# A change to a kernel

A Trainium2 kernel in raw Bass. Each change is traced through the code before it is run; then its result is given, and at the end why.

## The inputs

The reference program's inputs, by name, type and shape:

~~~text
x: float32 [8, 128, 512]
ctx_4096: float32 [8, 128, 512]
mask_BxSxS2_bk0: bool [8, 128, 128]
L0_xattn_position_bias: float32 [32, 128, 128]
L0_xattn_ln_weight: float32 [512]
L0_xattn_w_q: float32 [4096, 512]
L0_xattn_w_k: float32 [4096, 512]
L0_xattn_w_v: float32 [4096, 512]
L0_xattn_w_out: float32 [512, 4096]
L0_ffn_weight: float32 [512, 512]
L0_ffn_bias: float32 [512]
L0_ffn_gate_w: float32 [8, 512]
L0_ffn_in_channel_scale: float32 [8, 512]
L0_ffn_out_channel_scale: float32 [8, 512]
~~~

## The kernel

This version passes the check below. Parts that the changes do not touch are left out, as marked.

~~~python
from contextlib import ExitStack
import concourse.bass as bass
from concourse import mybir
F32 = mybir.dt.float32
F32R = mybir.dt.float32r
BF16 = mybir.dt.bfloat16
ALU = mybir.AluOpType
ACT = mybir.ActivationFunctionType
AX = mybir.AxisListType
P = 128
B = 8
D = 512
DC = D // P
NH = 32
HALF = B // 2
# ... lines 16 to 20 left out
E = 8
EPS = 1e-5
STACK = 64
# ... lines 24 to 28 left out
SLOT = {1: 0, 6: 1, 2: 2, 5: 3, 7: 4, 4: 5, 3: 6}
PART = {1: 0, 6: 1, 2: 1, 5: 2, 7: 2, 4: 3, 3: 3}
PARTS = (slice(0, 1), slice(1, 3), slice(3, 5), slice(5, 7))
# ... lines 32 to 47 left out
SPLIT = NH - 4
UNITS = [(h, half) for h in range(SPLIT) for half in range(2)] + [(h, half) for half in range(2) for h in range(SPLIT, NH)]
# ... lines 50 to 52 left out
def schedule():
    at = {group: n for n, group in enumerate(GROUPS)}
# ... lines 55 to 136 left out
    steps = [("WARM",), ("WS", 0), *[("WX", 0, part) for part in range(4)], ("WL", 1, 0), ("WL", 1, 1), ("VL", 0), ("WS", 1),
# ... lines 138 to 148 left out
        for slot in range(7):
# ... lines 150 to 154 left out
    def slot(j, early, middle, late, extra=(), copy_first=False):
        nxt = [("S", j + 1)] if j + 1 < len(UNITS) else []
        exps = [("EXP", j + 1)] if j + 1 < len(UNITS) else []
        norm = [("N", j + 1)] if j + 1 < len(UNITS) else []
        bias = [("BM", j + 2)] if j + 2 < len(UNITS) else []
        load = []
        if 1 <= bias_of(j + 2) < len(BIASES) - 2 and bias_of(j + 2) != bias_of(j + 3):
            load = [("BL", bias_of(j + 2) + 2)]
        if copy_first:
            return [*nxt, *early, ("T", j), *exps, *bias, *load, *middle, *norm, *extra, ("PV", j), *late]
        return [*nxt, *exps, *early, *bias, *load, ("T", j), *middle, *norm, *extra, ("PV", j), *late]
    def swift(j, early, middle, late):
        return slot(j, early, middle, late, copy_first=True)
    def outs(p, *which):
        return [("OUT", p, b) for b in which]
    q = at[QUERIES[0]]
    for p in range(SPLIT // 2):
        j = 4 * p
        n = q + p + 2
        prod = {i: product(n, i) for i in SLOT}
        m = NPAIR + p + 2
        load, sums = [], []
        if n + 1 < len(GROUPS):
            load = [("WL", m + 1, 0), ("WL", m + 1, 1)]
            sums = [("WS", m + 1), ("WX", m + 1, 0)]
        if p == 0:
            first = q + 1
            steps += slot(j, product(first, 7) + prod[1], product(first, 3), [], [("WX", m, 2)])
            steps += slot(j + 1, prod[6] + product(first, 4), prod[2], [("WO", p)], [("WX", m, 3)])
        else:
            o = p - 1
# ... lines 186 to 209 stand in the diff
    group_at = {group: n for n, group in enumerate(GROUPS)}
    def count(*kinds):
        found = [step for step in steps if step[0] in kinds]
        assert len(set(found)) == len(found)
        return {step: n + 1 for n, step in enumerate(found)}
# ... lines 215 to 218 left out
    nth_out = {step[1:]: n for step, n in count("OUT").items()}
# ... lines 220 to 223 left out
    for kind in ("S", "EXP", "N", "T", "PV", "BM"):
        assert [step[1] for step in count(kind)] == list(range(len(UNITS)))
    unit_at = {unit: j for j, unit in enumerate(UNITS)}
    with ExitStack() as ctx:
# ... lines 228 to 231 left out
        def sem(name):
            return ctx.enter_context(nc.semaphore(name))
# ... lines 234 to 244 left out
        stats, mean_var = sb("stats", [P, B, 6], F32), sb("mean_var", [P, B, 2], F32)
        var_eps, std, rstd = sb("var_eps", [P, B], F32), sb("std", [P, B], F32), sb("rstd", [P, B], F32)
# ... lines 247 to 249 left out
        logit_neg_max = sb("logit_neg_max", [P, B], F32)
# ... lines 251 to 258 left out
        k_first, v_first = sb("k_first", [P, 2, B * P], F32), sb("v_first", [P, B, 2 * P], F32)
        probs, probs_t = sb("probs", [P, 2, HALF, P], F32), sb("probs_t", [P, 2, HALF * P], F32)
        k_second, v_second = sb("k_second", [P, 2, B * P], F32), sb("v_second", [P, B, 2 * P], F32)
        o_hi, o_lo = sb("o_hi", [P, 2, B * P], F32R), sb("o_lo", [P, 2, B * P], F32R)
        wo_raw = sb("wo_raw", [P, 2, D], F32)
        wo_hi, wo_lo = sb("wo_hi", [P, 2, D], F32R), sb("wo_lo", [P, 2, D], F32R)
        ffn_bias_bc = sb("ffn_bias_bc", [P, D], F32)
        scales_raw = sb("scales_raw", [STACK, 2, D], F32)
        routing = sb("routing", [P, B, STACK], F32)
        gate_sb, exps = sb("gate_sb", [P, DC, E], F32), sb("exps", [P, B, E], F32)
        gap = sb("gap", [P, 12 * 256 - 3 * D - B * STACK - DC * E - B * E], F32)
        bias_mask = sb("bias_mask", [P, 2, HALF, P], F32)
        acc = sb("acc", [P, B, D], F32)
        k_tiles, v_tiles = [k_first, k_second], [v_first, v_second]
# ... lines 273 to 275 left out
        mask_words = early[:, 6, 0:B * P // 4].bitcast(mybir.dt.uint32)
        mask_u8 = early[:, 6, 0:B * P // 4].bitcast(mybir.dt.uint8).rearrange("p (b k) -> p b k", k=P)
        scaled_hi = x_hi[:, 0:4].rearrange("p b c t -> p b (c t)")
        scaled_lo = x_lo[:, 0:4].rearrange("p b c t -> p b (c t)")
        sign_w = x_hi[:, 4:6].rearrange("p b c t -> p (b c) t")
# ... lines 281 to 291 stand in the diff
        t_bank, o_bank = bank("t"), bank("o")
        x_bank = [t_bank, o_bank]
        d_w, d_big, d_ctx = [sem("d_w0"), sem("d_w1")], sem("d_big"), [sem(f"d_ctx{n}") for n in range(4)]
        d_save = [sem(f"d_save{n}") for n in range(3)]
        d_x, d_lnw, d_mask = [sem(f"d_x{n}") for n in range(4)], sem("d_lnw"), sem("d_mask")
        d_acc = sem("d_acc")
        d_k, d_v = [sem("d_k0"), sem("d_k1")], [sem("d_v0"), sem("d_v1")]
        d_bias, d_wo = [sem("d_bias0"), sem("d_bias1")], sem("d_wo")
        d_ffn_w, d_ffn_small, d_out = sem("d_ffn_w"), sem("d_ffn_small"), sem("d_out")
        pe_warm, pe_prod, pe_x, pe_s, pe_t = [sem(n) for n in ("pe_warm", "pe_prod", "pe_x", "pe_s", "pe_t")]
        pe_pv, pe_out, pe_nt, pe_gate, pe_rt = [sem(n) for n in ("pe_pv", "pe_out", "pe_nt", "pe_gate", "pe_rt")]
        pe_scale, pe_ffn, pe_os = sem("pe_scale"), sem("pe_ffn"), sem("pe_os")
        a_read, a_whi, a_vhi, a_chi, a_xhi = sem("a_read"), sem("a_whi"), sem("a_vhi"), sem("a_chi"), sem("a_xhi")
# ... lines 305 to 321 stand in the diff
        def attention_tiles(p, half):
            if p == SPLIT // 2 + 1 and half == 0:
                return x_hi[:, 0:2, 1], x_lo[:, 0:2, 1]
            if p == SPLIT // 2 and half == 1:
                return x_hi[:, 2:4, 1], x_lo[:, 2:4, 1]
            return o_hi[:, :, half * HT:(half + 1) * HT], o_lo[:, :, half * HT:(half + 1) * HT]
        def output_tiles(p):
            if p == SPLIT // 2:
                return [tiles[:, 0:4].rearrange("p (k a) t -> p k (a t)", a=2) for tiles in (w_hi, w_lo)]
            if p == SPLIT // 2 + 1:
                return x_lo[:, 5], x_lo[:, 6]
# ... lines 333 to 342 stand in the diff
                    parts[step[0]](*step[1:])
        def banks_of(n):
            if n >= NKV + 2:
                return proj_bank
            return (proj_bank, out_bank, s_bank)[(n - NKV) % 3]
# ... lines 348 to 361 left out
            return part == 3 and m < NPAIR and m % 2 == 1
        def split_tiles(m, part):
            if own_tail(m, part):
                return tail_hi[:], tail_lo[:]
# ... lines 366 to 377 stand in the diff
            return max(unit_at[2 * p + k, half] for k in range(2) for half in range(2)) + 1
        CTX_SOURCE = {1: c_raw[:, 0], 2: c_raw[:, 1], 3: c_raw[:, 3], 7: c_sums[:, 0], 5: c_sums[:, 1], 6: c_raw[:, 2],
                      4: c_sums[:, 0]}
        X_SOURCE = {1: big_stage[:, 0], 2: big_stage[:, 1], 3: big_stage[:, 3], 7: big_stage[:, 5], 5: big_stage[:, 4],
# ... lines 382 to 386 left out
        def _(sp):
            def pair_weights(m, row):
# ... lines 389 to 394 left out
                elif m:
# ... lines 396 to 412 left out
            def save(n, name):
# ... lines 414 to 419 left out
                else:
                    pair, b = 2 * (2 * index[0] + i), j * HALF + index[1]
# ... lines 422 to 430 left out
            def x_load(i):
                if i >= HALF:
                    sp.wait_ge(v_hs, i - HALF + 1)
                sp.dma_start(x_tiles[:, i % HALF], x[i]).then_inc(d_x[i % HALF], 16)
# ... lines 435 to 451 left out
            def bias_load(i):
# ... lines 453 to 455 left out
            def output_weights(p):
                if p == 0:
                    sp.wait_ge(pe_prod, max(last_of(n) for n in range(NKV)))
                else:
                    sp.wait_ge(g_wo_lo, p)
                sp.dma_start(wo_raw[:], wo[p]).then_inc(d_wo, 16)
            def residual_load():
                sp.wait_ge(pe_x, B)
                for tiles in halves:
                    sp.dma_start(acc[:, tiles], x[tiles].rearrange("b t n -> t b n")).then_inc(d_acc, 16)
            def small_loads():
                sp.wait_ge(g_clear, 1)
                sp.dma_start(ffn_bias_bc[:], ffn_bias.rearrange("(a n) -> a n", a=1).to_broadcast([P, D])).then_inc(d_ffn_small, 16)
                for row in (0, E, 32):
                    sp.dma_start(scales_raw[row:row + E], scales).then_inc(d_ffn_small, 16)
                sp.dma_start(gate_sb[:], gate_t).then_inc(d_ffn_small, 16)
            def ffn_weights():
                for part in range(4):
                    sp.wait_ge(*low_done(2 * NPAIR - 1, part))
                sp.dma_start(ffn_raw, ffn_w).then_inc(d_ffn_w, 16)
            def store(i):
                if i < B - 1:
                    sp.wait_ge(g_res, i + 1)
                else:
# ... lines 480 to 486 stand in the diff
            pool.memset(ident[:], 0.0).then_inc(g_zero, 1)
            pool.wait_ge(g_zero, 1)
            pool.affine_select(out=ident[:], in_=ident[:], compare_op=ALU.not_equal, fill=1.0, base=0,
                               pattern=[[-1, P]], channel_multiplier=1).then_inc(g_ident, 1)
            def pair_sums(m):
                for row in range(2):
                    pool.wait_ge(d_w[row], 16 * (m + 1))
                pool.tensor_tensor(w_stage[:, 4], w_stage[:, 0], w_stage[:, 5], ALU.subtract).then_inc(g_wsum, 1)
                pool.wait_ge(g_wsum, 4 * m + 1)
                pool.tensor_tensor(w_stage[:, 1], w_stage[:, 6], w_stage[:, 4], ALU.subtract).then_inc(g_wsum, 1)
                pool.tensor_tensor(w_stage[:, 3], w_stage[:, 5], w_stage[:, 6], ALU.add).then_inc(g_wsum, 1)
                pool.wait_ge(g_wsum, 4 * m + 2)
                pool.tensor_tensor(w_stage[:, 7], w_stage[:, 2], w_stage[:, 1], ALU.subtract).then_inc(g_wsum, 1)
            def query_weights_low(m, part):
# ... lines 501 to 504 left out
                pool.tensor_tensor(lo, w_stage[:, STAGED[part]], hi.bitcast(F32), ALU.subtract).then_inc(g_wlo, 1)
            def bias_and_mask(j):
# ... lines 507 to 513 left out
                pool.tensor_tensor(bias_mask[:, j % 2], bias_raw[:, i % 2][:, None, :].to_broadcast([P, HALF, P]),
                                   mask_neg[:, halves[half], :], ALU.add).then_inc(g_bm, 1)
            def output_weights_low(p):
                hi, lo = output_tiles(p)
                pool.wait_ge(a_wo_hi, p + 1)
                pool.tensor_tensor(lo, wo_raw[:], hi.bitcast(F32), ALU.subtract).then_inc(g_wo_lo, 1)
            def clear():
                pool.wait_ge(pe_prod, max(last_of(n) for n in range(NKV)))
                pool.memset(scales_raw[:], 0.0).then_inc(g_clear, 1)
                pool.memset(routing[:], 0.0).then_inc(g_clear, 1)
# ... lines 524 to 539 stand in the diff
                pool.wait_ge(v_prod, i + 1)
# ... lines 541 to 547 stand in the diff
                act.wait_ge(pe_prod, nth_product[n, 1])
                if n >= 3 and n - 3 < NKV:
                    act.wait_ge(d_save[n % 3], 64 * (n // 3))
                elif n >= 3:
                    act.wait_ge(pe_s, last_score(n - 3 - NKV))
                act.activation(ring[:, n % 3, 0], banks_of(n)[0][:], ACT.Copy).then_inc(a_read, 1)
            def c11(n):
                act.wait_ge(pe_prod, nth_product[n, 2])
                act.activation(ring[:, n % 3, RESULT["C11"]], banks_of(n)[0][:], ACT.Copy).then_inc(a_read, 1)
            def weights_high(m, part):
# ... lines 558 to 569 left out
                act.activation(hi, w_stage[:, STAGED[part]], ACT.Copy).then_inc(a_whi, 1)
            def values_high(g, i):
# ... lines 572 to 577 left out
                if g:
                    act.wait_ge(pe_prod, nth_product[group_at["V", g - 1, HALF - 1], i])
                act.activation(v_hi[:, SLOT[i]], V_SOURCE[i], ACT.Copy).then_inc(a_vhi, 1)
            def ctx_high(i):
# ... lines 582 to 585 left out
                act.activation(c_hi[:, SLOT[i]], CTX_SOURCE[i], ACT.Copy).then_inc(a_chi, 1)
# ... lines 587 to 593 left out
            def x_transposed(i):
# ... lines 595 to 598 left out
                act.activation(big_stage[:, 2 * half:2 * half + 2, :, t * P:(t + 1) * P].rearrange("p b c t -> p (b c) t"),
                               x_bank[i % 2][:].rearrange("p (c t) -> p c t", c=DC), ACT.Copy).then_inc(a_xt, 1)
            def x_high(i):
# ... lines 602 to 605 left out
                act.wait_ge(pe_prod, nth_product[group_at["V", NVG - 1, HALF - 1], i])
                act.activation(x_hi[:, SLOT[i]], X_SOURCE[i], ACT.Copy).then_inc(a_xhi, 1)
            def exponentials(j):
                act.wait_ge(v_max, j + 1)
                for b in range(HALF):
                    col = j % 2 * HALF + b
                    last = act.activation(probs[:, j % 2, b, :], probs[:, j % 2, b, :], ACT.Exp,
                                          bias=neg_max[:, col:col + 1], accum_out=row_sum[:, col:col + 1])
                last.then_inc(a_exp, 1)
            def transposed(j):
# ... lines 616 to 618 left out
                act.activation(probs_t[:, j % 2, :], t_bank[:], ACT.Copy).then_inc(a_pt, 1)
            def out_high(j):
                h, half = UNITS[j]
                act.wait_ge(pe_pv, j + 1)
                before = {(SPLIT // 2 + 1, 1): SPLIT // 2 - 1}.get((h // 2, half), h // 2 - 1)
                if (h // 2, half) in ((SPLIT // 2 + 1, 0), (SPLIT // 2, 1)):
                    act.wait_ge(pe_prod, 7 * len(GROUPS))
                elif h >= 2:
                    act.wait_ge(pe_out, max(nth_out[before, half * HALF + b] for b in range(HALF)))
                act.activation(attention_tiles(h // 2, half)[0][:, h % 2], o_bank[:], ACT.Copy).then_inc(a_ohi, 1)
            def output_weights_high(p):
                act.wait_ge(d_wo, 16 * (p + 1))
                if p >= SPLIT // 2:
                    act.wait_ge(pe_prod, 7 * len(GROUPS))
                elif p:
                    act.wait_ge(pe_out, max(nth_out[p - 1, b] for b in range(B)))
                act.activation(output_tiles(p)[0], wo_raw[:], ACT.Copy).then_inc(a_wo_hi, 1)
            def ffn_root(half):
                root(std, var_eps, half, v_fvar)
            def signs(c):
                if c == 0:
                    act.wait_ge(d_ffn_w, 16)
# ... lines 641 to 664 stand in the diff
                act.wait_ge(pe_rt, p + 1)
                if p >= 2:
                    act.wait_ge(pe_scale, 2 * (p - 1))
                    act.wait_ge(pe_os, 2 * (p - 1))
                act.activation(routing_t[:, p % 2, :], s_bank[0][0:STACK, 0:2 * P], ACT.Copy).then_inc(a_rt, 1)
            def scaled_high(p):
                toks = slice(2 * p * P, 2 * (p + 1) * P)
                if p == 2:
                    act.wait_ge(pe_out, max(nth_out[SPLIT // 2, HALF + b] for b in range(HALF)))
# ... lines 674 to 689 stand in the diff
            chain = [0]
            def link(instruction):
                chain[0] += 1
                instruction.then_inc(v_chain, 1)
                dve.wait_ge(v_chain, chain[0])
# ... lines 695 to 712 left out
            def key_weights_low(m, part):
# ... lines 714 to 717 left out
                dve.tensor_tensor(lo, w_stage[:, STAGED[part]], hi.bitcast(F32), ALU.subtract).then_inc(v_wlo, 1)
            def values_low(g, i):
                dve.wait_ge(a_vhi, nth_value_split[g, i])
                dve.tensor_tensor(v_lo[:, SLOT[i]], V_SOURCE[i], v_hi[:, SLOT[i]].bitcast(F32), ALU.subtract).then_inc(v_vlo, 1)
            def value_sums(g):
# ... lines 723 to 727 left out
                dve.tensor_tensor(big_stage[:, 2], big_stage[:, 0], big_stage[:, 2], ALU.subtract).then_inc(v_vsum, 1)
                dve.wait_ge(v_vsum, 3 * g + 2)
                dve.tensor_tensor(big_stage[:, 5], big_stage[:, 3], big_stage[:, 2], ALU.subtract).then_inc(v_vsum, 1)
            def value_last_sum(g):
                dve.wait_ge(v_vlo, nth_value_split[g, 5])
                dve.wait_ge(v_vsum, 3 * g + 3)
                dve.tensor_tensor(big_stage[:, 4], big_stage[:, 1], big_stage[:, 5], ALU.subtract).then_inc(v_vs4, 1)
            def ctx_sum(name):
                if name == "T3":
                    dve.wait_ge(d_ctx[2], 16)
                    dve.wait_ge(d_ctx[3], 16)
                    dve.tensor_tensor(c_sums[:, 0], c_raw[:, 3], c_raw[:, 2], ALU.subtract).then_inc(v_csum, 1)
                elif name == "T1":
                    dve.wait_ge(d_ctx[0], 16)
                    dve.tensor_tensor(c_sums[:, 1], c_raw[:, 2], c_raw[:, 0], ALU.subtract).then_inc(v_csum, 1)
# ... lines 743 to 745 left out
                else:
# ... lines 747 to 749 left out
                    dve.tensor_tensor(c_sums[:, 0], c_raw[:, 1], c_raw[:, 2], ALU.subtract).then_inc(v_csum, 1)
            def ctx_low(i):
                dve.wait_ge(a_chi, nth_ctx_split[i])
                dve.tensor_tensor(c_lo[:, SLOT[i]], CTX_SOURCE[i], c_hi[:, SLOT[i]].bitcast(F32), ALU.subtract).then_inc(v_clo, 1)
            def x_sum(name):
                if name == "T3":
                    dve.wait_ge(a_xt, B)
                    dve.tensor_tensor(big_stage[:, 5], big_stage[:, 3], big_stage[:, 2], ALU.subtract).then_inc(v_xsum, 1)
                elif name == "T1":
                    dve.tensor_tensor(big_stage[:, 4], big_stage[:, 2], big_stage[:, 0], ALU.subtract).then_inc(v_xsum, 1)
# ... lines 760 to 766 left out
            def variances(half, ready):
                for i in range(B)[halves[half]]:
                    last = dve.bn_aggr(mean_var[:, i, :], stats[:, i, :])
                link(last)
                dve.tensor_scalar(var_eps[:, halves[half]], mean_var[:, halves[half], 1], EPS, None, ALU.add).then_inc(ready, 1)
            def input_statistics(half):
                for i in range(B)[halves[half]]:
                    dve.wait_ge(d_x[i % HALF], 16 * (half + 1))
                    last = dve.bn_stats(stats[:, i, :], x_tiles[:, i % HALF, :])
# ... lines 776 to 784 left out
            def rms_reciprocals(half):
                dve.wait_ge(a_sqrt, ROOTS["rms", half])
                tiles = halves[half]
                dve.tensor_scalar(res_scale[:, tiles], rstd[:, tiles], 1.0, None, ALU.add).then_inc(v_res, 1)
                dve.scalar_tensor_tensor(out=res_shift[:, tiles], in0=mean_var[:, tiles, 0], scalar=-1.0, in1=rstd[:, tiles],
                                         op0=ALU.mult, op1=ALU.mult).then_inc(v_res, 1)
# ... lines 791 to 793 left out
            def normed(i):
                if i:
                    dve.wait_ge(v_h, i)
                dve.tensor_scalar(hs_tile, x_tiles[:, i % HALF, :], mean_var[:, i, 0:1], rstd[:, i:i + 1],
                                  ALU.subtract, ALU.mult).then_inc(v_hs, 1)
# ... lines 799 to 803 left out
                dve.scalar_tensor_tensor(out=h_tiles[:, i % 2, :], in0=hs_tile, scalar=rrms[:, i:i + 1],
                                         in1=lnw_bc, op0=ALU.mult, op1=ALU.mult).then_inc(v_h, 1)
            def x_low(i):
                dve.wait_ge(a_xhi, nth_x_split[i])
                dve.tensor_tensor(x_lo[:, SLOT[i]], X_SOURCE[i], x_hi[:, SLOT[i]].bitcast(F32), ALU.subtract).then_inc(v_xlo, 1)
            def residual(i):
                dve.wait_ge(d_acc, 16 * (i // HALF + 1))
                dve.wait_ge(v_res, 4)
                dve.tensor_scalar(acc[:, i, :], acc[:, i, :], res_scale[:, i:i + 1], res_shift[:, i:i + 1],
                                  ALU.mult, ALU.add).then_inc(v_start, 1)
            def masks():
                dve.wait_ge(d_mask, 16)
                dve.tensor_scalar(mask_neg[:], mask_u8, -1.0, MASKED, ALU.add, ALU.mult).then_inc(v_mask, 1)
                dve.tensor_reduce(row_valid[:], mask_u8, axis=AX.X, op=ALU.max).then_inc(v_mask, 1)
            def scores(j):
# ... lines 819 to 828 left out
                dve.tensor_reduce(neg_max[:, halves[j % 2]], probs[:, j % 2], axis=AX.X, op=ALU.max, negate=True).then_inc(v_max, 1)
            def normalise(j):
                cols = halves[j % 2]
                dve.wait_ge(a_exp, j + 1)
                link(dve.reciprocal(inv_sum[:, cols], row_sum[:, cols]))
                link(dve.tensor_tensor(inv_sum[:, cols], inv_sum[:, cols], row_valid[:, halves[UNITS[j][1]]], ALU.mult))
                dve.tensor_tensor(probs[:, j % 2], probs[:, j % 2], inv_sum[:, cols, None].to_broadcast([P, HALF, P]),
                                  ALU.mult).then_inc(v_probs, 1)
            def out_low(j):
# ... lines 838 to 840 left out
                dve.tensor_tensor(lo[:, h % 2], o_bank[:], hi[:, h % 2].bitcast(F32), ALU.subtract).then_inc(v_olo, 1)
            def add_out(p, b):
# ... lines 843 to 848 left out
                dve.tensor_tensor(acc[:, b, :], out_bank[n % 2][:], acc[:, b, :], ALU.add).then_inc(v_acc, 1)
            def ffn_statistics(b):
                dve.wait_ge(v_acc, nth_out[LAST, b])
                dve.bn_stats(stats[:, b, :], acc[:, b, :]).then_inc(v_stats, 1)
            def ffn_norms(half):
                dve.wait_ge(v_stats, (half + 1) * HALF)
                variances(half, v_fvar)
            def normal_scales(half):
                tiles = halves[half]
                dve.wait_ge(a_sqrt, ROOTS["ffn", half])
# ... lines 859 to 874 stand in the diff
                dve.wait_ge(a_rexp, p + 1)
                if p == 0:
                    dve.wait_ge(g_clear, 2)
                link(dve.reciprocal(exps_inv[:, pair], exps_sum[:, pair]))
                for i in (2 * p, 2 * p + 1):
                    high = routing[:, i, :].rearrange("p (a r) -> p a r", a=2)[:, :, 0:E]
                    last = dve.tensor_scalar(high.bitcast(F32R), exps[:, i, None, :].to_broadcast([P, 2, E]), exps_inv[:, i:i + 1],
                                             None, ALU.mult)
                link(last)
                for i in (2 * p, 2 * p + 1):
                    last = dve.scalar_tensor_tensor(out=routing[:, i, E:2 * E], in0=exps[:, i, :], scalar=exps_inv[:, i:i + 1],
# ... lines 886 to 917 stand in the diff
                    dve.wait_ge(g_xb, B)
                    dve.tensor_tensor(acc[:, i, :], acc[:, i, :], res_tiles[:, i % 2, :], ALU.add).then_inc(v_last_res, 1)
            walk({"E6": e6, "E65": e65, "C22": c22, "C12": c12, "C21": c21, "WX": key_weights_low, "VX": values_low,
# ... lines 921 to 928 stand in the diff
            def take(bank_tensor):
                if bank_tensor.name in freed:
                    pe.wait_ge(*freed[bank_tensor.name])
                return bank_tensor
            def read_by(bank_tensor, semaphore, value):
                freed[bank_tensor.name] = (semaphore, value)
            def both(pair, *index):
                return pair[0][index], pair[1][index]
            everything = slice(None)
            def three(to, pairs, done, first=True):
                for n, ((left_hi, left_lo), (right_hi, right_lo)) in enumerate(pairs):
                    pe.matmul(to[:], left_hi, right_hi, start=first and n == 0, stop=False, skip_group_check=True)
                    pe.matmul(to[:], left_lo, right_hi, start=False, stop=False, skip_group_check=True)
                    last = pe.matmul(to[:], left_hi, right_lo, start=False, stop=n == len(pairs) - 1, skip_group_check=True)
                last.then_inc(done, 1)
            def product(n, i):
                kind, *index = GROUPS[n]
                to = take(banks_of(n)[0 if i in FIRST_BANK else 1])
# ... lines 947 to 949 left out
                if kind == "V":
                    if index[1] == 0:
                        pe.wait_ge(v_vlo, nth_value_split[index[0], i])
                    toks = slice(index[1] * P, (index[1] + 1) * P)
                    pairs = [(both(acts, everything, SLOT[i], c, toks), both((v_hi, v_lo), everything, SLOT[i], c)) for c in range(2)]
                else:
# ... lines 956 to 958 left out
                    slot = SLOT[i] - PARTS[PART[i]].start
# ... lines 960 to 963 left out
            def warm_up():
                pe.wait_ge(g_ident, 1)
                for _ in range(WARM_UP):
                    last = pe.transpose(s_bank[0][:, 0:P], ident[:], ident[:])
                last.then_inc(pe_warm, 1)
                pe.wait_ge(pe_warm, 1)
            def transpose_tile(to, tile, done):
                for c in range(DC):
                    last = pe.transpose(to[:, c * P:(c + 1) * P], tile[:, c * P:(c + 1) * P], ident[:])
                last.then_inc(done, 1)
# ... lines 974 to 977 left out
            def score(j):
# ... lines 979 to 985 left out
                for b in range(HALF):
                    keys = k_tiles[p % 2][:, i, half * HT + b * P:half * HT + (b + 1) * P]
                    last = pe.matmul(to[:, b * P:(b + 1) * P], queries[:, b * P:(b + 1) * P], keys, start=True, stop=True)
                last.then_inc(pe_s, 1)
                read_by(to, v_score, j + 1)
            def transpose_probs(j):
                pe.wait_ge(v_probs, j + 1)
                to = take(t_bank)
                for b in range(HALF):
                    last = pe.transpose(to[:, b * P:(b + 1) * P], probs[:, j % 2, b, :], ident[:])
                last.then_inc(pe_t, 1)
                read_by(to, a_pt, j + 1)
            def probs_times_values(j):
# ... lines 999 to 1002 left out
                to = take(o_bank)
                for b in range(HALF):
                    last = pe.matmul(to[:, b * P:(b + 1) * P], v_tiles[p % 2][:, half * HALF + b, i * P:(i + 1) * P],
                                     probs_t[:, j % 2, b * P:(b + 1) * P], start=True, stop=True)
                last.then_inc(pe_pv, 1)
                read_by(to, v_olo, j + 1)
            def output(p, b):
                n = nth_out[p, b]
                tiles, attended = output_tiles(p), attention_tiles(p, b // HALF)
                toks = slice(b % HALF * P, (b % HALF + 1) * P)
                pe.wait_ge(g_wo_lo, p + 1)
                pe.wait_ge(v_olo, max(unit_at[2 * p + k, b // HALF] for k in range(2)) + 1)
                to = take(out_bank[n % 2])
                three(to, [(both(attended, everything, k, toks), both(tiles, everything, k, everything))
# ... lines 1017 to 1033 stand in the diff
            def transpose_routing(p):
                pe.wait_ge(v_routing, p + 1)
                to = take(s_bank[0])
                for i in (2 * p, 2 * p + 1):
                    last = pe.transpose(to[0:STACK, i % 2 * P:(i % 2 + 1) * P], routing[:, i, :], ident[:])
                last.then_inc(pe_rt, 1)
                read_by(to, a_rt, p + 1)
            def routed_scales(p):
                pe.wait_ge(a_rt, p + 1)
# ... lines 1043 to 1049 stand in the diff
                    last.then_inc(pe_scale, 1)
                    read_by(to, v_y, 2 * p + k + 1)
            def routed_out_scale(i):
                to = take(out_bank[1])
                pe.matmul(to[:], routing_t[:, i // 2 % 2, i % 2 * P:(i % 2 + 1) * P], scales_split[:, 1, :], start=True,
                          stop=True).then_inc(pe_os, 1)
                read_by(to, a_os, i + 1)
            def ffn_product(i):
                if i == 0:
                    pe.wait_ge(a_sign, DC)
                to = take(proj_bank[i % 2])
                toks = slice(i * P, (i + 1) * P)
                for c in range(DC):
                    if c % 2 == 0:
                        pe.wait_ge(*scaled_low_done(i // 2, c // 2))
                    pe.matmul(to[:], scaled_hi[:, c, toks], sign_w[:, c, :], start=c == 0, stop=False)
                    last = pe.matmul(to[:], scaled_lo[:, c, toks], sign_w[:, c, :], start=False, stop=c == DC - 1)
                last.then_inc(pe_ffn, 1)
                read_by(to, v_prod, i + 1)
            walk({"WARM": warm_up, "P": product, "X": transpose_x, "S": score, "T": transpose_probs,
                  "PV": probs_times_values, "OUT": output, "TX": ffn_transpose, "G": router, "RT": transpose_routing,
                  "R": routed_scales, "OS": routed_out_scale, "M": ffn_product})
# ... lines 1072 to 1100 left out
~~~

## The check

Each version is built for the chip and then run in the instruction-level simulator with its race detector on. The run must end, and the outputs must be finite and agree with the reference within bounds. A version can fail by a data race, a semaphore race, a deadlock, NaN or inf, wrong values, a read of memory that it has not written, or a refusal by the build. The simulator fills memory that was never written with NaN and refuses most reads of bytes that still belong to an earlier tile. The race detector takes semaphore waits and drains, with what follows from them, as order. Queue order serves between TensorE's matmuls and transposes, except in the row-tile case below; on another engine it does not order a compute instruction's write after an earlier compute instruction's read, whatever the distance. It also counts as data races, when nothing orders them, two engines on one PSUM bank and 32-partition quadrant, reads included; two matmuls from different row tiles of one tiling mode into one bank and quadrant; and two Pool instructions in which different Q7 cores both read or both write the same 16 partitions, the cores being counted from each operand's start partition. A wait on an engine's compute instruction covers its earlier compute instructions. Most reads of SBUF or PSUM bytes last written under another tensor's name are refused, padding included.

## Change 1, to the kernel above

~~~diff
--- before.py
+++ after.py
@@ -186,24 +186,26 @@
             steps += slot(j, outs(o, 3, 4), prod[1], outs(o, 5), [("WX", m, 1)])
             steps += slot(j + 1, outs(o, 6) + prod[6], outs(o, 7), prod[2] + [("WO", p)], [("WX", m, 2), ("WX", m, 3)])
         steps += slot(j + 2, prod[5] + prod[7], prod[3], [], [("WOL", p + 1), *load])
-        steps += slot(j + 3, prod[4] + outs(p, 0), outs(p, 1), outs(p, 2), [("KV", p + 2), *sums])
+        split_output = [("WO", p + 1)] if 2 * p + 2 == SPLIT else []
+        steps += slot(j + 3, prod[4] + outs(p, 0), outs(p, 1), outs(p, 2), [("KV", p + 2), *sums, *split_output])
     j = 2 * SPLIT
     a, b, c = SPLIT // 2 - 1, SPLIT // 2, SPLIT // 2 + 1
     steps += [("FW",)]
-    steps += swift(j, outs(a, 3), outs(a, 4), [("WO", b), ("WOL", c), ("SIGN", 0)])
-    steps += swift(j + 1, outs(a, 5), outs(a, 6), [("SIGN", 1), ("SCALES",)])
-    steps += swift(j + 2, outs(b, 0), outs(b, 1), [("WO", c), ("SIGN", 2)])
-    steps += swift(j + 3, [], outs(b, 2), [*outs(b, 3), ("SIGN", 3)])
-    steps += swift(j + 4, outs(c, 0), outs(c, 1), [*outs(c, 2), ("ST", 0), ("ST", 1), *outs(c, 3)])
-    steps += swift(j + 5, [], [("ST", 2), ("ST", 3), ("LN2", 0), *outs(a, 7)], [("LS", 0), ("NT", 0), ("NT", 1)])
-    steps += swift(j + 6, [], [("TX", 0), ("TX", 1)], [("NT", 2), ("NT", 3), *outs(b, 4), *outs(b, 5)])
-    steps += swift(j + 7, [], [("TX", 2), ("TX", 3), ("G", 0)], [*outs(b, 6)])
-    steps += [("ROUTE", 0), *outs(b, 7), ("G", 1), *outs(c, 4), ("RT", 0), ("RTC", 0), ("ST", 4), ("ROUTE", 1), *outs(c, 5), ("ST", 5),
-              ("R", 0), ("RT", 1), ("RTC", 1), *outs(c, 6), ("Y", 0), ("YL", 0), ("ST", 6), ("R", 1), *outs(c, 7), ("Y", 1), ("YL", 1),
-              ("ST", 7), ("LN2", 1), ("OS", 0), ("OS", 1), ("LS", 1), ("NT", 4), ("NT", 5), ("M", 0), ("TX", 4), ("TX", 5), ("NT", 6), ("NT", 7),
-              ("G", 2), ("M", 1), ("TX", 6), ("TX", 7), ("ROUTE", 2), ("G", 3), ("OS", 2), ("RT", 2), ("RTC", 2), ("ROUTE", 3), ("M", 2),
-              ("R", 2), ("RT", 3), ("RTC", 3), ("Y", 2), ("YL", 2), ("OS", 3), ("M", 3), ("R", 3), ("OS", 4), ("Y", 3), ("YL", 3), ("M", 4),
-              ("OS", 5), ("M", 5), ("OS", 6), ("M", 6), ("OS", 7), ("M", 7)]
+    steps += swift(j, outs(a, 3), outs(a, 4), [("WOL", c), ("SIGN", 0)])
+    steps += swift(j + 1, outs(a, 5), outs(a, 6), [("SIGN", 1), ("WO", c)])
+    steps += swift(j + 2, outs(a, 7), outs(b, 0), [("SIGN", 2)])
+    steps += swift(j + 3, outs(b, 1), outs(b, 2), [("SIGN", 3)])
+    steps += swift(j + 4, outs(b, 3), outs(c, 0), [*outs(c, 1), ("SCALES",), *outs(c, 2)])
+    steps += swift(j + 5, [], [("ST", 0), ("ST", 1), ("ST", 2), *outs(c, 3)], [])
+    steps += swift(j + 6, [], [("ST", 3), ("LN2", 0), *outs(b, 4)], [("LS", 0)])
+    steps += swift(j + 7, outs(b, 5), [("NT", 0), ("NT", 1), *outs(b, 6)], [("NT", 2), ("NT", 3)])
+    steps += [*outs(b, 7), ("TX", 0), ("TX", 1), *outs(c, 4), ("ST", 4), ("TX", 2), ("TX", 3), *outs(c, 5), ("ST", 5), ("G", 0),
+              *outs(c, 6), ("ST", 6), ("ROUTE", 0), *outs(c, 7), ("ST", 7), ("RT", 0), ("RTC", 0), ("LN2", 1), ("G", 1), ("R", 0),
+              ("LS", 1), ("NT", 4), ("NT", 5), ("NT", 6), ("NT", 7), ("TX", 4), ("TX", 5), ("OS", 0), ("TX", 6), ("TX", 7), ("OS", 1),
+              ("ROUTE", 1), ("Y", 0), ("G", 2), ("YL", 0), ("RT", 1), ("RTC", 1), ("G", 3), ("ROUTE", 2), ("R", 1), ("M", 0), ("Y", 1),
+              ("RT", 2), ("RTC", 2), ("YL", 1), ("MP", 0), ("OS", 2), ("M", 1), ("ROUTE", 3), ("R", 2), ("Y", 2), ("MP", 1), ("OS", 3),
+              ("RT", 3), ("RTC", 3), ("YL", 2), ("M", 2), ("R", 3), ("Y", 3), ("MP", 2), ("OS", 4), ("M", 3), ("YL", 3), ("MP", 3),
+              ("M", 4), ("MP", 4), ("OS", 5), ("M", 5), ("MP", 5), ("OS", 6), ("M", 6), ("MP", 6), ("OS", 7), ("M", 7), ("MP", 7)]
     return steps
 def xattn_ffn(nc, x, ctx_t, mask, pos_bias, ln_w, wq, wk, wv, wo, ffn_w, ffn_bias, gate_t, scales, out):
     steps = schedule()
@@ -281,11 +283,11 @@
         routing_t = x_hi[0:STACK, 6, 0].rearrange("p (a t) -> p a t", a=2)
         scales_split = x_lo[0:STACK, 4]
         ffn_raw = w_stage[:].rearrange("p (c h) t -> p c (h t)", h=2)
-        nt_tiles = ffn_raw
-        y_tiles = [wo_raw[:, k] for k in range(2)]
+        nt_pairs = [ffn_raw[:, 0:2], ffn_raw[:, 2:4], *[k[:, 1].rearrange("p (r n) -> p r n", r=2) for k in (k_first, k_second)]]
+        y_pairs = [wo_raw[:], k_second[:, 0].rearrange("p (r n) -> p r n", r=2)]
         res_tiles = k_first[:, 0].rearrange("p (r n) -> p r n", r=2)
         n_tiles = ring[:, (NKV + LAST - 2) % 3]
-        out_scale_tiles = v_first[:].rearrange("p (i r) n -> p i (r n)", r=2)
+        out_scale_halves = [v[:].rearrange("p (i r) n -> p i (r n)", r=2) for v in (v_first, v_second)]
         proj_bank = [bank("proj0"), bank("proj1")]
         out_bank = [bank("out0"), bank("out1")]
         s_bank = [bank("s0"), bank("s1")]
@@ -305,17 +307,18 @@
         a_xt, a_sqrt, a_exp, a_pt, a_ohi = sem("a_xt"), sem("a_sqrt"), sem("a_exp"), sem("a_pt"), sem("a_ohi")
         a_wo_hi = sem("a_wo_hi")
         a_nt, a_rexp, a_rt, a_os, a_yhi = sem("a_nt"), sem("a_rexp"), sem("a_rt"), sem("a_os"), sem("a_yhi")
-        a_sign, a_n = sem("a_sign"), sem("a_n")
+        a_sign, a_n, a_scales = sem("a_sign"), sem("a_n"), sem("a_scales")
         v_read, v_wlo, v_vlo, v_clo, v_xlo = sem("v_read"), sem("v_wlo"), sem("v_vlo"), sem("v_clo"), sem("v_xlo")
         v_csum, v_score, v_max, v_probs = sem("v_csum"), sem("v_score"), sem("v_max"), sem("v_probs")
         v_olo, v_acc, v_mask, v_hs, v_h = sem("v_olo"), sem("v_acc"), sem("v_mask"), sem("v_hs"), sem("v_h")
         v_chain, v_var, v_ms = sem("v_chain"), sem("v_var"), sem("v_ms")
         v_fvar, v_rstd, v_rmax, v_routing = sem("v_fvar"), sem("v_rstd"), sem("v_rmax"), sem("v_routing")
         v_y, v_ylo, v_prod, v_stats = sem("v_y"), sem("v_ylo"), sem("v_prod"), sem("v_stats")
-        v_scales, v_last_res = sem("v_scales"), sem("v_last_res")
+        v_last_res, v_n, v_scales = sem("v_last_res"), sem("v_n"), sem("v_scales")
         v_vsum, v_vs4, v_xsum, v_res, v_start = sem("v_vsum"), sem("v_vs4"), sem("v_xsum"), sem("v_res"), sem("v_start")
         g_zero, g_ident, g_bm, g_wsum, g_wlo = sem("g_zero"), sem("g_ident"), sem("g_bm"), sem("g_wsum"), sem("g_wlo")
-        g_wo_lo, g_xb, g_res, g_clear, g_ylo = sem("g_wo_lo"), sem("g_xb"), sem("g_res"), sem("g_clear"), sem("g_ylo")
+        g_wo_lo, g_xb, g_res, g_clear = sem("g_wo_lo"), sem("g_xb"), sem("g_res"), sem("g_clear")
+        g_ylo = sem("g_ylo")
         ON_POOL = NPAIR + 3
         halves = [slice(0, HALF), slice(HALF, B)]
         ROOTS = {("ln", 0): 1, ("rms", 0): 2, ("ln", 1): 3, ("rms", 1): 4, ("ffn", 0): 5, ("ffn", 1): 6}
@@ -333,10 +336,9 @@
             return wo_hi[:], wo_lo[:]
         def ffn_bank(i):
             return proj_bank[i % 2] if i < HALF else s_bank[i % 2]
-        def gate_bank(p):
-            return proj_bank[p] if p < 2 else t_bank
-        def in_scale_bank(p, k):
-            return proj_bank[k] if p == 0 else (o_bank, s_bank[1])[k]
+        in_scale_bank = [o_bank, out_bank[0]]
+        def normal_done(i):
+            return (a_n, i + 1) if i < HALF else (v_n, i - HALF + 1)
         def walk(parts):
             for step in steps:
                 if step[0] in parts:
@@ -366,12 +368,8 @@
             return w_hi[:, PARTS[part]], w_lo[:, PARTS[part]]
         def ctx_low_done(i):
             return v_clo, nth_ctx_split[i]
-        nth_scaled_low_pool = {pk: n + 1 for n, pk in enumerate([(0, 0), (0, 1), (1, 0), (1, 1), (2, 1), (3, 1)])}
-        nth_scaled_low = {(2, 0): 1, (3, 0): 2}
         def scaled_low_done(p, k):
-            if (p, k) in nth_scaled_low_pool:
-                return g_ylo, nth_scaled_low_pool[p, k]
-            return v_ylo, nth_scaled_low[p, k]
+            return (g_ylo if k else v_ylo), p + 1
         def last_of(n):
             return max(nth_product[n, i] for i in SLOT)
         def last_score(p):
@@ -480,7 +478,7 @@
                     sp.wait_ge(v_last_res, 1)
                 sp.dma_start(out[i], acc[:, i, :]).then_inc(d_out, 16)
             walk({"WL": pair_weights, "VL": value_weights, "SAVE": save, "ML": mask_load, "XL": x_load, "KV": keys_and_values,
-                  "BL": bias_load, "WOL": output_weights, "AL": residual_load, "SMALL": small_loads, "FW": ffn_weights, "M": store})
+                  "BL": bias_load, "WOL": output_weights, "AL": residual_load, "SMALL": small_loads, "FW": ffn_weights, "MP": store})
             sp.wait_ge(d_out, 16 * B)
         @block.gpsimd
         def _(pool):
@@ -524,16 +522,13 @@
             def ffn_bias_on(i):
                 if i == 0:
                     pool.wait_ge(d_ffn_small, 80)
-                pool.wait_ge(a_n, i + 1)
+                pool.wait_ge(*normal_done(i))
                 pool.tensor_tensor(acc[:, i, :], acc[:, i, :], ffn_bias_bc[:], ALU.add).then_inc(g_xb, 1)
             def scaled_low(p):
-                toks = slice(2 * p * P, 2 * (p + 1) * P)
-                for k in range(2):
-                    if (p, k) in nth_scaled_low_pool:
-                        chunks = slice(2 * k, 2 * k + 2)
-                        pool.wait_ge(a_yhi, 2 * p + k + 1)
-                        pool.tensor_tensor(scaled_lo[:, chunks, toks], y_tiles[k].rearrange("p (c t) -> p c t", c=2),
-                                           scaled_hi[:, chunks, toks].bitcast(F32), ALU.subtract).then_inc(g_ylo, 1)
+                toks, chunks = slice(2 * p * P, 2 * (p + 1) * P), slice(2, 4)
+                pool.wait_ge(a_yhi, 2 * p + 2)
+                pool.tensor_tensor(scaled_lo[:, chunks, toks], y_pairs[p % 2][:, 1].rearrange("p (c t) -> p c t", c=2),
+                                   scaled_hi[:, chunks, toks].bitcast(F32), ALU.subtract).then_inc(g_ylo, 1)
             def last_sum(i):
                 if i == B - 1:
                     return
@@ -541,7 +536,7 @@
                 pool.wait_ge(g_xb, i + 1)
                 pool.tensor_tensor(acc[:, i, :], acc[:, i, :], res_tiles[:, i % 2, :], ALU.add).then_inc(g_res, 1)
             walk({"WS": pair_sums, "WX": query_weights_low, "BM": bias_and_mask, "WO": output_weights_low, "SMALL": clear,
-                  "NT": ffn_bias_on, "YL": scaled_low, "M": last_sum})
+                  "NT": ffn_bias_on, "YL": scaled_low, "MP": last_sum})
         @block.scalar
         def _(act):
             def first_read(n):
@@ -641,24 +636,25 @@
                     act.wait_ge(pe_prod, 7 * len(GROUPS))
                 act.activation(sign_w[:, c, :], ffn_raw[:, c, :], ACT.Sign).then_inc(a_sign, 1)
             def normal_tile(i):
-                act.wait_ge(v_rstd, i // HALF + 1)
+                if i >= HALF:
+                    return
+                act.wait_ge(v_rstd, 1)
                 if i == 0:
                     act.wait_ge(pe_s, last_score(LAST - 2))
-                elif i >= HALF:
-                    act.wait_ge(pe_nt, i - 3)
                 act.activation(n_tiles[:, i % 4, :], acc[:, i, :], ACT.Identity, bias=res_shift[:, i:i + 1],
                                scale=rstd[:, i:i + 1]).then_inc(a_n, 1)
+            def scales_high():
+                act.wait_ge(d_ffn_small, 80)
+                act.activation(scales_split, scales_raw[:], ACT.Copy).then_inc(a_scales, 1)
             def ffn_transposed(i):
                 act.wait_ge(pe_nt, i + 1)
                 if i == 0:
                     act.wait_ge(a_sign, DC)
-                elif i >= 4:
-                    act.wait_ge(v_y, 2 * (i // 2 - 1))
-                act.activation(nt_tiles[:, i % 4, :], ffn_bank(i)[:], ACT.Copy).then_inc(a_nt, 1)
+                act.activation(nt_pairs[i // 2][:, i % 2], ffn_bank(i)[:], ACT.Copy).then_inc(a_nt, 1)
             def router_exponentials(p):
                 act.wait_ge(v_rmax, p + 1)
                 for i in (2 * p, 2 * p + 1):
-                    last = act.activation(exps[:, i, :], gate_bank(p)[:, i % 2 * E:i % 2 * E + E], ACT.Exp,
+                    last = act.activation(exps[:, i, :], t_bank[:, i % 2 * E:i % 2 * E + E], ACT.Exp,
                                           bias=logit_neg_max[:, i:i + 1], accum_out=exps_sum[:, i:i + 1])
                 last.then_inc(a_rexp, 1)
             def routing_transposed(p):
@@ -674,16 +670,14 @@
                     act.wait_ge(pe_out, max(nth_out[SPLIT // 2 + 1, b] for b in range(HALF)))
                 for k in range(2):
                     act.wait_ge(v_y, 2 * p + k + 1)
-                    act.activation(scaled_hi[:, 2 * k:2 * k + 2, toks], y_tiles[k].rearrange("p (c t) -> p c t", c=2),
+                    act.activation(scaled_hi[:, 2 * k:2 * k + 2, toks], y_pairs[p % 2][:, k].rearrange("p (c t) -> p c t", c=2),
                                    ACT.Copy).then_inc(a_yhi, 1)
             def out_scale(i):
                 act.wait_ge(pe_os, i + 1)
-                if i >= 4:
-                    act.wait_ge(v_prod, i - 3)
-                act.activation(out_scale_tiles[:, i % 4, :], out_bank[1][:], ACT.Copy).then_inc(a_os, 1)
+                act.activation(out_scale_halves[i // HALF][:, i % HALF], out_bank[1][:], ACT.Copy).then_inc(a_os, 1)
             walk({"E1": first_read, "C11": c11, "WX": weights_high, "VX": values_high, "CX": ctx_high, "LN": layer_roots,
                   "RMS": rms_roots, "X": x_transposed, "XX": x_high, "EXP": exponentials, "T": transposed, "PV": out_high,
-                  "WO": output_weights_high, "SIGN": signs, "LN2": ffn_root, "NT": normal_tile, "TX": ffn_transposed, "G": router_exponentials,
+                  "WO": output_weights_high, "SIGN": signs, "SCALES": scales_high, "LN2": ffn_root, "NT": normal_tile, "TX": ffn_transposed, "G": router_exponentials,
                   "RTC": routing_transposed, "YL": scaled_high, "OS": out_scale})
         @block.vector
         def _(dve):
@@ -859,16 +853,22 @@
                 link(dve.reciprocal(rstd[:, tiles], std[:, tiles]))
                 dve.scalar_tensor_tensor(out=res_shift[:, tiles], in0=mean_var[:, tiles, 0], scalar=-1.0, in1=rstd[:, tiles],
                                          op0=ALU.mult, op1=ALU.mult).then_inc(v_rstd, 1)
-            def split_scales():
-                dve.wait_ge(d_ffn_small, 80)
-                link(dve.tensor_copy(scales_split, scales_raw[:]))
+            def normal_tile(i):
+                if i < HALF:
+                    return
+                dve.wait_ge(v_rstd, 2)
+                dve.wait_ge(pe_nt, i - HALF + 1)
+                dve.tensor_scalar(n_tiles[:, i % 4, :], acc[:, i, :], mean_var[:, i, 0:1], rstd[:, i:i + 1],
+                                  ALU.subtract, ALU.mult).then_inc(v_n, 1)
+            def scales_low():
                 low = slice(32, 32 + E)
+                dve.wait_ge(a_scales, 1)
                 dve.tensor_tensor(scales_split[low], scales_raw[low], scales_split[low].bitcast(F32),
-                                  ALU.subtract).then_inc(v_scales, 1)
+                                   ALU.subtract).then_inc(v_scales, 1)
             def logit_maxima(p):
                 pair = slice(2 * p, 2 * p + 2)
                 dve.wait_ge(pe_gate, p + 1)
-                dve.tensor_reduce(logit_neg_max[:, pair], gate_bank(p)[:, 0:2 * E].rearrange("p (t e) -> p t e", t=2), axis=AX.X,
+                dve.tensor_reduce(logit_neg_max[:, pair], t_bank[:, 0:2 * E].rearrange("p (t e) -> p t e", t=2), axis=AX.X,
                                   op=ALU.max, negate=True).then_inc(v_rmax, 1)
             def route(p):
                 pair = slice(2 * p, 2 * p + 2)
@@ -886,32 +886,27 @@
                                                     in1=routing[:, i, 0:E], op0=ALU.mult, op1=ALU.subtract)
                 last.then_inc(v_routing, 1)
             def scale_tiles(p):
-                pair = slice(2 * p % 4, 2 * p % 4 + 2)
                 for k in range(2):
                     dve.wait_ge(pe_scale, 2 * p + k + 1)
                     if p == 0:
                         dve.wait_ge(g_wo_lo, NPAIR)
-                    else:
-                        dve.wait_ge(*scaled_low_done(p - 1, k))
-                    nt_pair = nt_tiles[:, pair, :].rearrange("p r (c t) -> p c r t", c=DC)[:, 2 * k:2 * k + 2]
-                    dve.tensor_tensor(y_tiles[k].rearrange("p (c r t) -> p c r t", c=2, r=2),
-                                      in_scale_bank(p, k)[:].rearrange("p (c r t) -> p c r t", c=2, r=2), nt_pair,
+                    elif p >= 2:
+                        dve.wait_ge(*scaled_low_done(p - 2, k))
+                    nt_pair = nt_pairs[p].rearrange("p r (c t) -> p c r t", c=DC)[:, 2 * k:2 * k + 2]
+                    dve.tensor_tensor(y_pairs[p % 2][:, k].rearrange("p (c r t) -> p c r t", c=2, r=2),
+                                      in_scale_bank[k][:].rearrange("p (c r t) -> p c r t", c=2, r=2), nt_pair,
                                       ALU.mult).then_inc(v_y, 1)
             def scaled_low(p):
-                toks = slice(2 * p * P, 2 * (p + 1) * P)
-                for k in range(2):
-                    if (p, k) in nth_scaled_low_pool:
-                        continue
-                    chunks = slice(2 * k, 2 * k + 2)
-                    dve.wait_ge(a_yhi, 2 * p + k + 1)
-                    dve.tensor_tensor(scaled_lo[:, chunks, toks], y_tiles[k].rearrange("p (c t) -> p c t", c=2),
-                                      scaled_hi[:, chunks, toks].bitcast(F32), ALU.subtract).then_inc(v_ylo, 1)
+                toks, chunks = slice(2 * p * P, 2 * (p + 1) * P), slice(0, 2)
+                dve.wait_ge(a_yhi, 2 * p + 1)
+                dve.tensor_tensor(scaled_lo[:, chunks, toks], y_pairs[p % 2][:, 0].rearrange("p (c t) -> p c t", c=2),
+                                  scaled_hi[:, chunks, toks].bitcast(F32), ALU.subtract).then_inc(v_ylo, 1)
             def scale_product(i):
                 dve.wait_ge(pe_ffn, i + 1)
                 dve.wait_ge(a_os, i + 1)
                 if i >= 2:
                     dve.wait_ge(g_res, i - 1)
-                dve.tensor_tensor(res_tiles[:, i % 2, :], proj_bank[i % 2][:], out_scale_tiles[:, i % 4, :],
+                dve.tensor_tensor(res_tiles[:, i % 2, :], proj_bank[i % 2][:], out_scale_halves[i // HALF][:, i % HALF],
                                   ALU.mult).then_inc(v_prod, 1)
                 if i == B - 1:
                     dve.wait_ge(v_prod, B)
@@ -921,8 +916,8 @@
                   "VS": value_sums, "VS4": value_last_sum,
                   "CT": ctx_sum, "CX": ctx_low, "LN": input_statistics, "RMS": mean_squares, "RMSR": rms_reciprocals, "H": normed,
                   "XT": x_sum, "XX": x_low, "RES": residual, "MASK": masks, "S": scores, "N": normalise,
-                  "PV": out_low, "OUT": add_out, "ST": ffn_statistics, "LN2": ffn_norms, "LS": normal_scales,
-                  "SCALES": split_scales, "G": logit_maxima, "ROUTE": route, "Y": scale_tiles, "YL": scaled_low, "M": scale_product})
+                  "PV": out_low, "OUT": add_out, "ST": ffn_statistics, "LN2": ffn_norms, "LS": normal_scales, "NT": normal_tile,
+                  "SCALES": scales_low, "G": logit_maxima, "ROUTE": route, "Y": scale_tiles, "YL": scaled_low, "MP": scale_product})
         @block.tensor
         def _(pe):
             freed = {}
@@ -1017,17 +1012,17 @@
                            for k in range(2)], pe_out)
                 read_by(to, v_acc, n)
             def ffn_transpose(i):
-                pe.wait_ge(a_n, i + 1)
+                pe.wait_ge(*normal_done(i))
                 transpose_tile(take(ffn_bank(i)), n_tiles[:, i % 4, :], pe_nt)
                 read_by(ffn_bank(i), a_nt, i + 1)
             def router(p):
                 if p == 0:
                     pe.wait_ge(d_ffn_small, 80)
-                to = take(gate_bank(p))
+                to = take(t_bank)
                 for i in (2 * p, 2 * p + 1):
                     pe.wait_ge(a_nt, i + 1)
                     for c in range(DC):
-                        last = pe.matmul(to[:, i % 2 * E:i % 2 * E + E], nt_tiles[:, i % 4, c * P:(c + 1) * P], gate_sb[:, c, :],
+                        last = pe.matmul(to[:, i % 2 * E:i % 2 * E + E], nt_pairs[p][:, i % 2, c * P:(c + 1) * P], gate_sb[:, c, :],
                                          start=c == 0, stop=c == DC - 1)
                 last.then_inc(pe_gate, 1)
                 read_by(to, a_rexp, p + 1)
@@ -1043,7 +1038,7 @@
                 if p == 0:
                     pe.wait_ge(v_scales, 1)
                 for k in range(2):
-                    to = take(in_scale_bank(p, k))
+                    to = take(in_scale_bank[k])
                     for c in (2 * k, 2 * k + 1):
                         last = pe.matmul(to[:, c % 2 * 2 * P:(c % 2 + 1) * 2 * P], scales_split[:, 0, c * P:(c + 1) * P],
                                          routing_t[:, p % 2, :], start=True, stop=True)
~~~

### Trace

1. Hunks in order, no verdict.
 - `schedule`: `WO` 14 goes to slot 55 through `split_output`, `WO` 15 to slot 57. OUT, ST, LN2, NT and SCALES move, and "MP" steps are new.
 - Views: `nt_pairs` (w_stage, `k_first[:, 1]`, `k_second[:, 1]`), `y_pairs` (wo_raw, `k_second[:, 0]`), `out_scale_halves` (v_first, v_second).
 - Semaphores: `a_scales` and `v_n` are new.
 - `gate_bank` becomes t_bank. `in_scale_bank` becomes `[o_bank, out_bank[0]]`. `normal_done` and a simpler `scaled_low_done` appear.
 - SP and Pool: store and `last_sum` follow "MP". Pool bias waits `normal_done`. Pool keeps the low half k=1.
 - ACT: NT only for i<4, `scales_high`, new TX and OS targets, fewer waits.
 - DVE: NT for i>=4, `scales_low`, new Y waits, low half k=0, MP.
 - PE: TX waits `normal_done`; router and R use the new banks.

2. Can `WO` 14 run so early? With SPLIT = 28, `2 * p + 2 == SPLIT` gives p=13, slot 55. ACT waits `d_wo` 240 and `pe_prod` `7 * len(GROUPS)`. At p=13, n is q+15, and `prod[4]`, its last product, is in that slot's early list, before the extras. `w_hi[:, 0:4]` and `w_lo[:, 0:4]` therefore have no pending product. WOL 14 stands in slot 54, and WOL 15 waits `g_wo_lo` 15. No cycle.

3. Outputs against attention tiles. Units 56..59 are heads 28..31 half 0, 60..63 half 1. `out_high(56)` waits outs of pair 13, b 0..3; `outs(a, 3)` is early in slot 56, ahead of PV 56. `out_high(62)` uses the `before` entry and waits pair 13, b 4..7; `outs(a, 7)` is in slot 58. OUT(14,0) in slot 58 needs PV 57; OUT(15,0) in slot 60 needs PV 59; OUT(14,4) in slot 62 needs PV 61; OUT(15,4) is in the tail after PV 63. Each producer comes first. Every pair's b=0..7 appears once.

4. Is acc complete when ST reads it? `nth_out[LAST, b]` counts in step order. (14,3) in slot 60 precedes (15,3) in slot 61; (14,7) opens the tail before (15,7). ST 3 is in slot 62, ahead of LN2 0. The counts cover all pairs.

5. The split normal tile. DVE at i=4 waits `v_rstd` 2 and `pe_nt` 1; at i=7, `pe_nt` 4. LS 1 and TX 0..3 precede. Slot i%4 of `n_tiles` was read by transpose i-4, exactly the awaited one. ACT's wait for pair 13's scores is inherited through `pe_nt`. Does Pool overwrite acc early? Pool waits `a_n` i+1 or `v_n` i-3; i=7 gives 4. `mean_var` and `rstd` as `[P, 1]` scalars are linked or covered by `v_rstd` 2, so no stale pointer scalar, the hazard the Trainium skill's VectorE page warns of. The formula (acc - mean)*rstd equals ACT's rstd*acc + shift.

6. `nt_pairs` without the removed wait on `v_y`. Four pairs, no reuse. Pairs 0 and 1 overwrite `ffn_raw` after `a_sign` DC, a wait still printed for i==0. Pair 2 is `k_first[:, 1]`: ACT at i=4 waits `pe_nt` 5, and TX 4 is behind every score on PE, which the check's rule covers. Pair 3 the same with `pe_nt` 7. Each view is [P,2,512]. Y's read of pair p: ROUTE p waited `a_rexp` p+1, which follows `pe_gate`, whose matmuls waited `a_nt`.

7. `y_pairs`. Y 0 waits `g_wo_lo` NPAIR, so `wo_raw` is consumed (Pool's low follows ACT's high). Y 1 writes `k_second[:, 0]` after `pe_scale` 3, past all scores. Y 2 waits `(v_ylo, 1)` for k=0 and `(g_ylo, 1)` for k=1; both come after `a_yhi`, so ACT's read is done too. Y 3 waits 2. `v_ylo` and `g_ylo` each have one incrementing engine, in order p=0..3. `res_tiles` is `k_first[:, 0]`, disjoint from these.

8. scaled_hi and scaled_lo over x tiles. p=2,3 fall on the c=1 half where pair 14 half 1 and pair 15 half 0 live. `scaled_high` at p==2 waits OUT(14, 4..7); the wait on OUT(15, 0..3) is printed too, and both OUT groups precede YL 2. DVE's and Pool's low writes follow `a_yhi` 5 and 6, inheriting this.

9. PSUM banks. t_bank: G 0 follows T 63 by `a_pt`; later routers take `a_rexp`, and ACT's read there follows DVE's through `v_rmax`. o_bank at R 0 waits `v_olo` 64, after ACT's own read. `out_bank[0]` waits the last `v_acc` on it, and no OUT follows R 0. OS uses `out_bank[1]` alone. `s_bank[0]`: RT 0, then TX 4 on `a_rt` 1, TX 6 on `a_nt` 5, RT 1 on `a_nt` 7. proj banks: TX 0..3, then M on `a_nt` and `v_prod`. Ordered throughout.

10. Out scales. OS i writes eight distinct slots, so the dropped `v_prod` wait is not needed; v_second is free since `pe_os` 5 is behind PV 63. MP i waits `a_os` i+1 and reads the same index.

11. `routing_t` reuse: RTC 2 waits `pe_scale` 2 and `pe_os` 2 (R 0, OS 0, OS 1 earlier). RTC 3 waits 4 and 4; OS 2 and OS 3 precede RT 3. OS 2 stands behind R 1's `a_rt` 2, OS 4 behind R 2, OS 6 behind R 3.

12. Deadlock walk of the tail. NT 4..7 come after LS 1 and TX 3; G 2 after TX 5, G 3 after TX 7; R 2 after Y 1, R 3 after Y 2. M 2 needs YL 1 and MP 0, M 4 YL 2 and MP 2, M 6 YL 3 and MP 4: all earlier. MP 5 has OS 5 and M 5 before it. MP 2 waits `g_res` 1 from MP 0. Every wait points backward or to the same step's earlier stage. All four "M" readers are renamed except PE's, which stays "M" as scheduled.

13. `scales_high`: who still reads `x_lo[0:64, 4]`? Only x products; ACT's earlier waits on `pe_prod` (`signs`, and `WO` 14) precede it in its queue. It waits `d_ffn_small` 80 itself. `scales_low` waits `a_scales`, starts all operands at partition 32, and R 0 waits `v_scales`. The float32r copy is legal on ScalarE.

14. Weighing: no fault found. The riskiest new access is ACT's write of `k_first[:, 1]` at TX 4, closed by `act.wait_ge(pe_nt, i + 1)`; next Y 2's reuse, closed by `dve.wait_ge(*scaled_low_done(p - 2, k))`. Unprinted overlays and the part of `scaled_high` left out are a small residue. Forecast: the version should pass.

Verdict before the run: it passes the check (chance of passing: 88 in 100).

### Result

The version passed the check. It also gave the right result on a Trainium2 chip.

## Why change 1 passed

A near version failed with a data race:

~~~text
RaceCondition: Serialization hazard (Pool instruction with Q7 core 2 reading SBUF partitions 32-47 then Pool instruction with Q7 core 0 reading SBUF partitions 32-47): the earlier instruction is Pool instruction #267 and engine Pool is only synchronized with Pool instructions through #266 when the current instruction issues; two Q7 cores both reading, or both writing, the same 16 SBUF partitions at the same time can corrupt data and hang the Pool engine (seen on trn2 hardware). Make the Pool engine wait for the earlier instruction's completion before it issues the current one.
Earlier instruction:
[cut]
~~~

From that version to this one (the hunks that bear on the fault; one other is left out):

~~~diff
--- before.py
+++ after.py
@@ -315,9 +315,9 @@
         v_fvar, v_rstd, v_rmax, v_routing = sem("v_fvar"), sem("v_rstd"), sem("v_rmax"), sem("v_routing")
         v_y, v_ylo, v_prod, v_stats = sem("v_y"), sem("v_ylo"), sem("v_prod"), sem("v_stats")
-        v_last_res, v_n = sem("v_last_res"), sem("v_n")
+        v_last_res, v_n, v_scales = sem("v_last_res"), sem("v_n"), sem("v_scales")
         v_vsum, v_vs4, v_xsum, v_res, v_start = sem("v_vsum"), sem("v_vs4"), sem("v_xsum"), sem("v_res"), sem("v_start")
         g_zero, g_ident, g_bm, g_wsum, g_wlo = sem("g_zero"), sem("g_ident"), sem("g_bm"), sem("g_wsum"), sem("g_wlo")
         g_wo_lo, g_xb, g_res, g_clear = sem("g_wo_lo"), sem("g_xb"), sem("g_res"), sem("g_clear")
-        g_ylo, g_scales = sem("g_ylo"), sem("g_scales")
+        g_ylo = sem("g_ylo")
         ON_POOL = NPAIR + 3
         halves = [slice(0, HALF), slice(HALF, B)]
@@ -530,9 +530,4 @@
                 pool.tensor_tensor(scaled_lo[:, chunks, toks], y_pairs[p % 2][:, 1].rearrange("p (c t) -> p c t", c=2),
                                    scaled_hi[:, chunks, toks].bitcast(F32), ALU.subtract).then_inc(g_ylo, 1)
-            def scales_low():
-                low = slice(32, 32 + E)
-                pool.wait_ge(a_scales, 1)
-                pool.tensor_tensor(scales_split[low], scales_raw[low], scales_split[low].bitcast(F32),
-                                   ALU.subtract).then_inc(g_scales, 1)
             def last_sum(i):
                 if i == B - 1:
@@ -542,5 +537,5 @@
                 pool.tensor_tensor(acc[:, i, :], acc[:, i, :], res_tiles[:, i % 2, :], ALU.add).then_inc(g_res, 1)
             walk({"WS": pair_sums, "WX": query_weights_low, "BM": bias_and_mask, "WO": output_weights_low, "SMALL": clear,
-                  "NT": ffn_bias_on, "YL": scaled_low, "SCALES": scales_low, "MP": last_sum})
+                  "NT": ffn_bias_on, "YL": scaled_low, "MP": last_sum})
         @block.scalar
         def _(act):
@@ -866,4 +861,9 @@
                 dve.tensor_scalar(n_tiles[:, i % 4, :], acc[:, i, :], mean_var[:, i, 0:1], rstd[:, i:i + 1],
                                   ALU.subtract, ALU.mult).then_inc(v_n, 1)
+            def scales_low():
+                low = slice(32, 32 + E)
+                dve.wait_ge(a_scales, 1)
+                dve.tensor_tensor(scales_split[low], scales_raw[low], scales_split[low].bitcast(F32),
+                                   ALU.subtract).then_inc(v_scales, 1)
             def logit_maxima(p):
                 pair = slice(2 * p, 2 * p + 2)
@@ -918,5 +918,5 @@
                   "XT": x_sum, "XX": x_low, "RES": residual, "MASK": masks, "S": scores, "N": normalise,
                   "PV": out_low, "OUT": add_out, "ST": ffn_statistics, "LN2": ffn_norms, "LS": normal_scales, "NT": normal_tile,
-                  "G": logit_maxima, "ROUTE": route, "Y": scale_tiles, "YL": scaled_low, "MP": scale_product})
+                  "SCALES": scales_low, "G": logit_maxima, "ROUTE": route, "Y": scale_tiles, "YL": scaled_low, "MP": scale_product})
         @block.tensor
         def _(pe):
@@ -1037,5 +1037,5 @@
                 pe.wait_ge(a_rt, p + 1)
                 if p == 0:
-                    pe.wait_ge(g_scales, 1)
+                    pe.wait_ge(v_scales, 1)
                 for k in range(2):
                     to = take(in_scale_bank[k])
~~~

The place that could most easily have broken is the low half of the scale split. `low = slice(32, 32 + E)` starts every operand at partition 32.

In the near version the subtraction ran on Pool as `pool.tensor_tensor(scales_split[low], ...)`. By the check, Q7 cores are counted from an operand's start partition, so core 0 read partitions 32-47, as the message reports. The earlier Pool instruction #267 read them with core 2. That instruction is cut from the message; it is likely a `bias_and_mask` step walked ahead of `("SCALES",)`, whose printed operands start at partition 0; the near version's schedule is not printed, so its unit is not shown. Its one wait, `pool.wait_ge(a_scales, 1)`, shows ACT finished but not #267, and the message says Pool was synchronized only through #266.

Here `dve.tensor_tensor(scales_split[low], ...)` does the work on VectorE, after `dve.wait_ge(a_scales, 1)`, and PE waits `v_scales`. Every printed Pool compute operand starts at partition 0, so each 16 partitions stay with one core. The kernel before the change also split the scales on DVE.

The message supplies the rule against two cores on the same 16 partitions, and the check states it together with how the cores are counted. The GPSIMD page supports its base: consecutive Pool instructions are no barrier between cores. One hunk of the diff between the two versions is left out, so what it changes is not shown.

The trace in hindsight. Step 13 is nearest: it notes that `scales_low` "starts all operands at partition 32" and has the right waits. It never says that this start would be a hazard on Pool, and no step tests the Q7 rule; step 14 ranks other accesses as riskiest.

One false step. Step 14 speaks of "the part of scaled_high left out", but nothing there is left out: the listing and the diff are contiguous, and both `pe_out` waits at p==2 are printed.

Recounted and right: 240, slots 54 to 62, `pe_scale` 3, `g_res` 1, and the `pe_nt` values 1, 4, 5 and 7. Step 4 and the pair 13 claim in step 5 rest on `LAST`, and step 7 on `NPAIR`, both unprinted. The pass settles the doubt about overlays for the simulator; the stated chip result was also right.

To carry over. When a small elementwise operation on a slice that starts above partition 0 moves between engines, check whether it lands on Pool: there the Q7 cores are counted from the operand's start, so it needs a wait or an explicit drain between it and any Pool instruction in which other cores also read the partitions that it reads, or also write those that it writes.
